# A change to a kernel

A Trainium2 kernel in raw Bass. Each change is traced through the code before it is run; then its result is given, and at the end why.

## The inputs

The reference program's inputs, by name, type and shape:

~~~text
x: float32 [1250, 512]
src: int32 [41250]
dst: int32 [41250]
edge_attr_20: float32 [41250, 20]
edge_attr_3: float32 [41250, 3]
edge_weight: float32 [41250]
L0_gnn_W_in2f_s: float32 [128, 128]
L0_gnn_W_in2f_v: float32 [128, 128]
L0_gnn_Wf1: float32 [20, 128]
L0_gnn_bf1: float32 [128]
L0_gnn_Wf2: float32 [128, 768]
L0_gnn_bf2: float32 [768]
L0_gnn_W1_s: float32 [256, 128]
L0_gnn_W1_v: float32 [256, 128]
L0_gnn_W2_s: float32 [128, 128]
L0_gnn_W2_v: float32 [128, 128]
L0_ffn_Wg: float32 [512, 8]
L0_ffn_W1: float32 [8, 512, 1024]
L0_ffn_b1: float32 [8, 1024]
L0_ffn_W2: float32 [8, 1024, 512]
L0_ffn_b2: float32 [8, 512]
~~~

## The kernel

This version passes the check below. Parts that the changes do not touch are left out, as marked.

~~~python
import math
from contextlib import ExitStack
import numpy as np
import concourse.bass as bass
from concourse import mybir
from concourse.alu_op_type import AluOpType as ALU
F32 = mybir.dt.float32
I32 = mybir.dt.int32
BF16 = mybir.dt.bfloat16
F16 = mybir.dt.float16
ACT = mybir.ActivationFunctionType
AX = mybir.AxisListType
# ... lines 13 to 22 left out
QUAD = 4
TILES = -(-((EDGES + BUCKETS * (P - 1)) // P) // QUAD) * QUAD
QUADS = TILES // QUAD
# ... lines 26 to 40 left out
RING = 3
# ... lines 42 to 44 left out
BODIES = QUADS // RING
# ... lines 46 to 83 left out
def build(nc, x, src, rec_in, w_s, w_v, wf1, bf1, wf2, bf2, w1s, w1v, w2s, w2v,
          wg, wu, bu, wd, bd, out):
    ctx = ExitStack()
    with ctx:
# ... lines 88 to 120 left out
        recs = sb("recs", [P, RING, QUAD, REC])
        rec_t = sb("rec_t", [P, RING, P])
        h_t = sb("h_t", [P, RING, QUAD * P])
        soft = sb("soft", [P, 2, QUAD * P])
# ... lines 125 to 131 left out
        cnt, before, total, off, ends, tiles, upto, base, row_at = (
            h_flat[:, k * BUCKETS:(k + 1) * BUCKETS] for k in range(9))
# ... lines 134 to 146 left out
        wf1_sb = sb("wf1_sb", [P, QUAD, FDIM])
# ... lines 148 to 167 left out
        PS = ctx.enter_context(nc.psum_tensor("PS", [P, 8, 512], F32))
# ... lines 169 to 216 left out
        recs_in = [sem(f"recs_in{r}") for r in range(RING)]
        rows_in = [sem(f"rows_in{g}") for g in range(GRING)]
        t_done = sem("t_done")
        rec_t_ready = sem("rec_t_ready")
        m1_done = sem("m1_done")
        soft_chain = sem("soft_chain")
        ln_ready = sem("ln_ready")
        h_ready = sem("h_ready")
# ... lines 225 to 326 left out
        with nc.Block() as block:
            @block.sync
            def _(sp):
# ... lines 330 to 333 left out
                for to, of in ((w_in[:, 0, :], w_s), (w_in[:, 1, :], w_v),
                               *((wf1_sb[k * REC:k * REC + RBF, k, :], wf1) for k in range(QUAD)),
# ... lines 336 to 356 left out
                for t in range(0, BLOCKS, 2):
                    sp.wait_ge(prod_ready, 8 * QUAD + 2 * QUAD * t)
                    sp.dma_start(x1[:, t:t + 2, :], x.rearrange("(p t) h -> p t h", t=BLOCKS)[:, t:t + 2, :]
                                 ).then_inc(s_x1, 16)
                for part in range(2 * PARTS):
                    sp.wait_ge(prod_ready, (32 + 3 * part) * QUAD)
                    (load_up, load_down)[part // PARTS](sp, 1, 1, part % PARTS)
            @block.gpsimd
            def _(pool):
# ... lines 366 to 401 left out
                def weights():
                    pool.wait_ge(s_small, 16 * (10 + QUAD))
# ... lines 404 to 435 left out
                def gather_record(t):
                    q, k = t // QUAD, t % QUAD
                    if q >= RING:
                        hold(pool, prod_ready, t - RING * QUAD + 1, pool_passed)
                        pool.wait_ge(ohy_ready, t - RING * QUAD + 1)
                    nc.gpsimd.indirect_dma_start(
                        out=recs[:, q % RING, k, :], out_offset=None, in_=rec_d,
                        in_offset=bass.IndirectOffsetOnAxis(ap=inv_i[:, t:t + 1], axis=0)).then_inc(recs_in[q % RING], 16)
                def gather_source(t):
                    q, k = t // QUAD, t % QUAD
                    if k == 0:
                        hold(pool, recs_in[q % RING], 16 * QUAD * (q // RING + 1), pool_passed)
                    if t >= GRING:
                        hold(pool, prod_ready, t - GRING + 1, pool_passed)
                    nc.gpsimd.indirect_dma_start(
                        out=gath[:, t % GRING, :], out_offset=None, in_=table_d,
                        in_offset=bass.IndirectOffsetOnAxis(
                            ap=recs[:, q % RING, k, R_DST:R_DST + 1].bitcast(I32), axis=0)).then_inc(rows_in[t % GRING], 16)
# ... lines 454 to 463 left out
            def _(act):
# ... lines 465 to 467 left out
                                   PS[:, 2 + t % 2, 0:4 * BP].rearrange("p (k n) -> p k n", k=4)).then_inc(s_xte, 1)
                def evacuate_table(t):
                    act.wait_ge(s_tab, t + 1)
                    nc.scalar.copy(tab_sb[0:BP, t, :], PS[0:BP, 6 + t % 2, :]).then_inc(s_tabe, 1)
                def distance(m):
                    j = column(TURNS[m])
                    if m == 0:
                        act.wait_ge(i_name, 1)
                    if m >= FAR:
                        act.wait_ge(i_slot, m - FAR + 1)
                    nc.scalar.activation(far[:, m % FAR, :], iota_h[:, 0:P], ACT.Abs, bias=bucket[:, j:j + 1],
                                         scale=-1.0).then_inc(i_far, 1)
                def slot_one_hot(m):
                    n = TURNS[m]
                    j = column(n)
                    act.wait_ge(i_far, m + 1)
                    if n >= OH_RING:
                        act.wait_ge(i_done, n - OH_RING + 1)
                    nc.scalar.activation(slot_oh[:, n % OH_RING, :], far[:, m % FAR, :], ACT.Relu, bias=name[:, j:j + 1],
                                         scale=minus_name[:, j:j + 1]).then_inc(i_slot, 1)
                def slot_columns(first, last):
                    turns = range(scalars_until(first), scalars_until(last))
                    for m in turns:
                        distance(m)
                        if m > turns[0]:
                            slot_one_hot(m - 1)
                    slot_one_hot(turns[-1])
                act.wait_ge(s_sq, 1)
                nc.scalar.activation(squares[:, 0, :], squares[:, 3, :], ACT.Sqrt).then_inc(s_rt, 1)
                act.wait_ge(s_x, 16)
                for t in range(BLOCKS):
                    nc.scalar.activation(tab_sb[0:BP, t, :], x_sb[0:BP, t, :], ACT.Copy, scale=-1.0 / HID,
                                         accum_out=x_stat[0:BP, 0, t:t + 1]).then_inc(s_mean, 1)
                for t in range(BLOCKS):
                    act.wait_ge(s_mean, t + 1)
                    nc.scalar.activation(tab_sb[0:BP, t, :], x_sb[0:BP, t, :], ACT.Square, bias=x_stat[0:BP, 0, t:t + 1],
                                         accum_out=x_stat[0:BP, 1, t:t + 1]).then_inc(s_mean, 1)
                act.wait_ge(s_var, 1)
                nc.scalar.activation(rstd[0:BP, 1, :], rstd[0:BP, 0, :], ACT.Sqrt).then_inc(s_rt, 1)
                act.wait_ge(s_norm, 1)
                for t in range(BLOCKS):
                    nc.scalar.activation(x_sb[0:BP, t, :], x_sb[0:BP, t, :], ACT.Identity, bias=shift[0:BP, t:t + 1],
                                         scale=rstd[0:BP, 2, t:t + 1]).then_inc(s_xn, 1)
                act.wait_ge(s_cps, 2)
                nc.scalar.copy(c_raw, ps_d[0:96, :]).then_inc(s_cps, 1)
                evacuate_x(0)
                evacuate_x(1)
                for t in range(BLOCKS):
                    slot_columns(BESIDE * t, BESIDE * t + BESIDE // 2)
                    evacuate_table(t)
                    if t + 2 < BLOCKS:
                        evacuate_x(t + 2)
                    slot_columns(BESIDE * t + BESIDE // 2, BESIDE * (t + 1))
                slot_columns(BESIDE * BLOCKS, NCOLS)
                nc.scalar.preload_act_table_set("natural_log_exp_and_others")
                act.wait_ge(s_wready, 2)
                act.sem_inc(rec_t_ready, 1)
                act.wait_ge(s_cps, 4)
                act.wait_ge(s_zero, 16)
                nc.scalar.copy(c_rep[:, :], ps_d).then_inc(s_cps, 1)
                def evacuate_records(q, r):
                    act.wait_ge(t_done, q + 1)
                    nc.scalar.copy(rec_t[:, r, :], ps_t).then_inc(rec_t_ready, 1)
                def size_of_z(q):
                    act.wait_ge(m1_done, q + 1)
                    nc.scalar.activation(soft[:, 0, :], ps_h, ACT.Abs, bias=b1col[:, 0:1]).then_inc(soft_chain, 1)
                def exp_of_z(q):
                    act.wait_ge(soft_chain, 2 * q + 1)
                    nc.scalar.activation(soft[:, 0, :], soft[:, 0, :], ACT.Exp, scale=-1.0).then_inc(soft_chain, 1)
                def log_of_z(q, first=False):
                    act.wait_ge(soft_chain, 2 * q + 2)
                    if not first:
                        act.wait_ge(h_ready, q)
                    nc.scalar.activation(soft[:, 1, :], soft[:, 0, :], ACT.Ln, bias=1.0).then_inc(ln_ready, 1)
                def scaled_one_hots(t, r, k, slot):
                    act.wait_ge(oh_ready, t + 1)
                    for i in range(3):
                        last = nc.scalar.activation(oneh[:, slot, 1 + i, :], oneh[:, slot, 0, :], ACT.Copy,
                                                    scale=recs[:, r, k, R_VEC + i:R_VEC + i + 1])
                    last.then_inc(ohy_ready, 1)
# ... lines 548 to 571 stand in the diff
                    step(r, r)
                with act.Fori(1, BODIES) as i:
# ... lines 574 to 580 stand in the diff
                def newton_rsqrt(out_, v, root, tmp):
                    link(nc.vector.reciprocal(out_, root))
                    link(nc.vector.tensor_tensor(tmp, out_, out_, ALU.mult))
                    link(nc.vector.tensor_tensor(tmp, tmp, v, ALU.mult))
                    link(nc.vector.tensor_scalar(tmp, tmp, -0.5, 1.5, ALU.mult, ALU.add))
                    link(nc.vector.tensor_tensor(out_, out_, tmp, ALU.mult))
                def rounded(out_, in_, scale, shift):
                    link(nc.vector.tensor_scalar(out_, in_, scale, shift, ALU.mult, ALU.add))
                    link(nc.vector.tensor_scalar(out_, out_, MAGIC, None, ALU.add))
                    link(nc.vector.tensor_scalar(out_, out_, MAGIC, None, ALU.subtract))
                tail = slice(NCOLS - TAIL, NCOLS)
                def count_edges():
                    link(nc.vector.tensor_copy(target, src_i))
                    rounded(local, target, 1.0 / BUCKETS, -0.475)
                    link(nc.vector.scalar_tensor_tensor(out=bucket, in0=local, scalar=-float(BUCKETS), in1=target,
                                                        op0=ALU.mult, op1=ALU.add))
                    link(nc.vector.tensor_scalar(bad[:, tail], target[:, tail], NODES - 0.5, INVALID, ALU.is_ge, ALU.mult))
                    link(nc.vector.tensor_tensor(bucket[:, tail], bucket[:, tail], bad[:, tail], ALU.add))
                    for b in range(BUCKETS):
                        link.add(nc.vector.tensor_scalar(by_bucket(masks)[:, b, :], bucket, float(b), None, ALU.is_equal))
                    link.wait()
                    link(nc.vector.tensor_tensor_scan(scan, masks, masks, 0.0, ALU.add, ALU.bypass))
                    link(nc.vector.tensor_copy(ends, by_bucket(scan)[:, :, NCOLS - 1]))
                    link.add(nc.vector.tensor_copy(cnt[:, 0:1], ends[:, 0:1]))
                    link.add(nc.vector.tensor_tensor(cnt[:, 1:], ends[:, 1:], ends[:, :-1], ALU.subtract))
                    link.wait()
                    dve.sem_inc(s_tot, 1)
                def place_buckets():
                    dve.wait_ge(s_base, 1)
                    link(nc.vector.tensor_copy(h_flat[:, BUCKETS:3 * BUCKETS], ps_c))
                    rounded(tiles, total, 1.0 / P, 0.498)
                    link(nc.vector.tensor_tensor_scan(upto, tiles, tiles, 0.0, ALU.add, ALU.bypass))
                    link(nc.vector.tensor_tensor(base, upto, tiles, ALU.subtract))
                    link(nc.vector.tensor_scalar(row_at, base, float(P), -1.0, ALU.mult, ALU.add))
                    link(nc.vector.tensor_tensor(off, before, row_at, ALU.add))
                    link(nc.vector.tensor_tensor(off, off, cnt, ALU.add))
                    link(nc.vector.tensor_tensor(off, off, ends, ALU.subtract))
                def pick_places():
                    at = by_bucket(scan)
                    for b in range(BUCKETS):
                        nc.vector.scalar_tensor_tensor(out=at[:, b, :], in0=at[:, b, :], scalar=off[:, b:b + 1],
                                                       in1=by_bucket(masks)[:, b, :], op0=ALU.add, op1=ALU.mult
                                                       ).then_inc(s_pick, 1)
                def node_scales():
                    v, root, rs = (rstd[0:BP, k, :] for k in range(3))
                    dve.wait_ge(s_mean, 2 * BLOCKS)
                    link(nc.vector.tensor_scalar(v, x_stat[0:BP, 1, :], 1.0 / HID, EPS, ALU.mult, ALU.add))
                    dve.sem_inc(s_var, 1)
                    dve.wait_ge(s_rt, 2)
                    newton_rsqrt(rs, v, root, mv[0:BP, :, 1])
                    link(nc.vector.tensor_tensor(shift[0:BP, :], x_stat[0:BP, 0, :], rs, ALU.mult))
                    dve.sem_inc(s_norm, 1)
                def split_places():
                    tile, slot = target, bucket
                    dve.wait_ge(s_place, 1)
                    link(nc.vector.scalar_tensor_tensor(out=ps_place[:, tail], in0=bad[:, tail], scalar=65536.0,
                                                        in1=ps_place[:, tail], op0=ALU.mult, op1=ALU.add))
                    rounded(tile, ps_place, 1.0 / P, -0.498)
                    link(nc.vector.scalar_tensor_tensor(out=slot, in0=tile, scalar=-float(P), in1=ps_place,
                                                        op0=ALU.mult, op1=ALU.add))
                    dve.sem_inc(i_name, 1)
                def map_tiles():
                    link(nc.vector.tensor_copy(tile_f[:, 0], tile_i[:, :]))
                    link(nc.vector.tensor_tensor(bucket_le, tile_f[:, 0].unsqueeze(2).to_broadcast([P, TCOLS, BUCKETS]),
                                                 upto.unsqueeze(1).to_broadcast([P, TCOLS, BUCKETS]), ALU.is_ge))
                    link(nc.vector.tensor_reduce(tile_f[:, 1], bucket_le, AX.X, ALU.add))
                    link(nc.vector.tensor_scalar(tile_f[:, 1], tile_f[:, 1], BUCKETS - 1.0, float(HID), ALU.min, ALU.mult))
                    dve.sem_inc(s_map, 1)
                def column_one_hots(n):
                    slot, j = n % OH_RING, column(n)
                    if n >= OH_RING:
                        dve.wait_ge(i_done, n - OH_RING + 1)
                    last = nc.vector.tensor_scalar(tile_oh[:, slot, :], iota_h[:, 0:TILES], target[:, j:j + 1], None,
                                                   ALU.is_equal)
                    if not by_scalar(n):
                        last = nc.vector.tensor_scalar(slot_oh[:, slot, :], iota_h[:, 0:P], bucket[:, j:j + 1],
                                                       name[:, j:j + 1], ALU.is_equal, ALU.mult)
                    last.then_inc(i_oh, 1)
                def read_names():
                    part, at = parts[0].bitcast(I32), parts[1].bitcast(I32)
# ... lines 661 to 693 left out
                def hidden(q, r):
                    dve.wait_ge(ln_ready, q + 1)
                    nc.vector.scalar_tensor_tensor(out=h_t[:, r, :], in0=ps_h, scalar=b1col[:, 1:2],
                                                   in1=soft[:, 1, :], op0=ALU.max, op1=ALU.add).then_inc(h_ready, 1)
                def one_hot(t, r, k, slot, body, first=False):
                    rec = recs[:, r, k, :]
                    dve.wait_ge(recs_in[r], 16 * QUAD * body + 16 * QUAD)
# ... lines 701 to 704 left out
                def products(t, r, k, slot, body):
                    g, turn = (QUAD * r + k) % GRING, (QUAD * r + k) // GRING
                    s, v = gath[:, g, 0:FDIM], gath[:, g, FDIM:].rearrange("p (i f) -> p i f", i=3)
                    w = ps_w[slot].rearrange("p (k f) -> p k f", k=4)
                    dve.wait_ge(rows_in[g], body * 32 + 16 * turn + 16)
# ... lines 710 to 724 left out
                def step(q, r, body, ahead=True):
                    nxt, nbody = (r + 1) % RING, body + (r + 1) // RING
                    t = QUAD * q
                    for k in range(QUAD):
                        products(t + k, r, k, k, body)
                    for k in range(QUAD):
                        flush(t + k, k % SRING, first=isinstance(q, int) and q == k == 0)
                        if ahead:
                            one_hot(t + QUAD + k, nxt, k, k, nbody)
                        if k == 1 and ahead:
                            hidden(q + 1, nxt)
                for k in range(QUAD):
                    one_hot(k, 0, k, k, 0, first=True)
                hidden(0, 0)
                for r in range(RING):
                    step(r, r, 0)
                with dve.Fori(1, BODIES) as i:
                    for r in range(RING):
                        step(i * RING + r, r, i)
                for q in range(BODIES * RING, QUADS):
                    step(q, q % RING, q // RING, ahead=q < QUADS - 1)
            @block.tensor
            def _(pe):
# ... lines 748 to 759 left out
                    if t >= 2:
                        pe.wait_ge(s_xte, t - 1)
                    for k in range(4):
                        cols = x_sb[0:BP, t, 0:FDIM] if k == 0 else x_sb[0:BP, t, FDIM + k - 1:HID:3]
                        last = nc.tensor.transpose(PS[:, 2 + t % 2, k * BP:(k + 1) * BP], cols, ident[0:BP, 0:BP])
                    last.then_inc(s_xt, 1)
                def table_block(t):
                    pe.wait_ge(s_xte, t + 1)
                    if t >= 2:
                        pe.wait_ge(s_tabe, t - 1)
                    for k in range(4):
                        last = nc.tensor.matmul(PS[0:BP, 6 + t % 2, k * FDIM:(k + 1) * FDIM],
                                                prod[:, t % 2, k, 0:BP], w_in[:, min(k, 1), :],
                                                start=k == 0, stop=k == 3, skip_group_check=True)
                    last.then_inc(s_tab, 1)
                def add_column(n):
                    slot = n % OH_RING
                    pe.wait_ge(i_oh, n + 1)
                    if by_scalar(n):
                        pe.wait_ge(i_slot, scalars_until(n) + 1)
                    nc.tensor.matmul(ps_inv, slot_oh[:, slot, :], tile_oh[:, slot, :], start=n == 0, stop=n == NCOLS - 1
                                     ).then_inc(i_done, 1)
                transpose_x(0)
                transpose_x(1)
                pe.wait_ge(s_cps, 1)
                nc.tensor.matmul(ps_d[0:96, :], b1rep[:, :], wf2_sb[:, :, :].rearrange("p k f -> p (k f)"),
                                 start=True, stop=True).then_inc(s_cps, 1)
                pe.wait_ge(s_win, 1)
                for t in range(BLOCKS):
                    table_block(t)
                    if t + 2 < BLOCKS:
                        transpose_x(t + 2)
                    for j in range(BESIDE * t, BESIDE * (t + 1)):
                        add_column(j)
                pe.wait_ge(s_tabe, BLOCKS)
                pe.wait_ge(s_xte, BLOCKS)
                pe.wait_ge(s_wready, 2)
                nc.tensor.matmul(ps_d, ones_c[:, :], c_sb[:, :], start=True, stop=True).then_inc(s_cps, 1)
                for bank in ps_w:
                    nc.tensor.matmul(bank, ones_c[:, :], c_sb[:, :], start=True, stop=True).then_inc(seeded, 1)
                pe.wait_ge(s_map, 1)
                for k in range(TCOLS):
                    last = nc.tensor.transpose(PS[0:1, 4, k * P:(k + 1) * P], tile_f[:, 1, k:k + 1], ident[:, :])
                last.then_inc(s_mapped, 1)
                for j in range(BESIDE * BLOCKS, NCOLS):
                    add_column(j)
                pe.wait_ge(s_cps, 5)
                def transpose_records(q, r, body):
                    pe.wait_ge(recs_in[r], 16 * QUAD * body + 16 * QUAD)
                    hold(pe, rec_t_ready, q + 1, pe_passed)
                    nc.tensor.transpose(ps_t, recs[:, r].rearrange("p k c -> p (k c)"), ident[:, :]).then_inc(t_done, 1)
                def first_layer(q, r):
                    pe.wait_ge(rec_t_ready, q + 2)
                    for k in range(QUAD):
                        last = nc.tensor.matmul(ps_h[:, k * P:(k + 1) * P], wf1_sb[:, k, :], rec_t[:, r, :],
                                                start=k == 0, stop=k == QUAD - 1, skip_group_check=True)
                    last.then_inc(m1_done, 1)
                def second_layer(q, r, k, slot):
                    pe.wait_ge(h_ready, q + 1)
                    pe.wait_ge(seeded, QUAD * q + k + 1)
                    nc.tensor.matmul(ps_w[slot], h_t[:, r, k * P:(k + 1) * P],
                                     wf2_sb[:, :, :].rearrange("p k f -> p (k f)"),
                                     start=False, stop=True, skip_group_check=True).then_inc(w_ready, 1)
                def sum_tile(t, slot, bank, first=False):
                    pe.wait_ge(prod_ready, t + 1)
                    pe.wait_ge(ohy_ready, t + 1)
                    if not first:
                        pe.wait_ge(flushed, t - SRING + 1)
                    def plain(half):
                        return nc.tensor.matmul(
                            PS[0:WIDE, bank, half * 2 * FDIM:(half + 1) * 2 * FDIM], oneh[:, slot, 0, :],
                            prod[:, slot, 2 * half:2 * half + 2, :].rearrange("p k f -> p (k f)"),
                            start=half == 0, stop=half == 1, skip_group_check=True)
                    def scaled(i):
                        to = PS[WIDE:P, bank, :].rearrange("p (k f) -> p k f", k=4)[:, i:4:3 - i, :]
                        return nc.tensor.matmul(to, oneh[:, slot, 1 + i, :],
                                                prod[:, slot, P_Q:P_B + i + 1:1 + i, :],
                                                start=i == 0, stop=i == 2, skip_group_check=True)
                    scaled(0)
                    plain(0)
# ... lines 840 to 864 stand in the diff
            to = sums_t[:, at:at + SUMS].rearrange("p (g k n) -> p g k n", g=2, k=4)[:, :, :, b // BLOCKS:b // BLOCKS + 2 * n - 1:2]
            return copy(to, PS[:, bank, :].rearrange("p (k g n) -> p g k n", k=4, g=2)[:, :, :, 0:n])
        with nc.Block() as block:
            @block.sync
            def _(sp):
                sp.wait_ge(n_b, BLOCKS)
                for load in (load_up, load_down):
                    for part in range(PARTS):
                        load(sp, 0, 0, part)
                sp.wait_ge(n_x1, BLOCKS)
                sp.dma_start(out.rearrange("(p t) h -> p t h", t=BLOCKS), x1).then_inc(s_out0, 16)
                sp.wait_ge(n_xn, BLOCKS)
                sp.dma_start(xn_d.rearrange("(p t) h -> p t h", t=BLOCKS), xn).then_inc(s_xnd, 16)
            @block.gpsimd
            def _(pool):
                nc.gpsimd.iota(tok_i[:, 0, :], pattern=[[0, BLOCKS]], base=0, channel_multiplier=1).then_inc(g_tok, 1)
                nc.gpsimd.iota(tok_i[:, 1, :], pattern=[[1, BLOCKS]], base=0, channel_multiplier=0).then_inc(g_tok, 1)
            @block.scalar
            def _(act):
                def scalar_part(t):
                    z = PS[:, 2 + t % 2, 0:BP]
                    act.wait_ge(n_b, t + 1)
                    if t >= 1:
                        act.wait_ge(n_sc, t)
                    nc.scalar.activation(soft[:, 0, 0:BP], z, ACT.Abs, scale=1.0 / math.sqrt(2 * FDIM)).then_inc(n_sp, 1)
                    act.wait_ge(n_sp, 3 * t + 1)
                    nc.scalar.activation(soft[:, 0, 0:BP], soft[:, 0, 0:BP], ACT.Exp, scale=-1.0).then_inc(n_sp, 1)
                    if t >= 2:
                        act.wait_ge(n_c, t - 1)
                    nc.scalar.copy(sv_t[:, t % 2, 1:4, :], PS[:, 2 + t % 2, BP:4 * BP].rearrange("p (k n) -> p k n", k=3)
                                   ).then_inc(n_ve, 1)
                    act.wait_ge(n_sp, 3 * t + 2)
                    nc.scalar.activation(soft[:, 1, 0:BP], soft[:, 0, 0:BP], ACT.Ln, bias=1.0).then_inc(n_sp, 1)
                def even_sums(t):
                    act.wait_ge(n_t, 2 * t + 1)
                    take_sums(nc.scalar.copy, t, (0, 6)[t % 2]).then_inc(n_fa, 1)
                even_sums(0)
                even_sums(1)
                for t in range(BLOCKS):
                    if t + 2 < BLOCKS:
                        even_sums(t + 2)
                    scalar_part(t)
                act.wait_ge(n_x1, BLOCKS + 1)
                nc.scalar.activation(rstd[0:BP, 1, :], rstd[0:BP, 0, :], ACT.Ln).then_inc(n_ln, 1)
                act.wait_ge(n_ln, 1)
                nc.scalar.activation(rstd[0:BP, 2, :], rstd[0:BP, 1, :], ACT.Exp, scale=-0.5).then_inc(n_ln, 1)
                for t in range(BLOCKS):
                    act.wait_ge(n_xt, t + 1)
                    g = t // GROUP
                    if t == 2 * GROUP:
                        act.wait_ge(n_lg, 1)
                    if t == 0:
                        act.wait_ge(n_c, BLOCKS)
                    nc.scalar.copy(xn_t[g % 2][:, :, t % GROUP * BP:(t % GROUP + 1) * BP],
                                   PS[:, t % 2, 0:4 * BP].rearrange("p (k n) -> p k n", k=4)).then_inc(n_xte, 1)
                act.wait_ge(n_z, 1)
                nc.scalar.activation(probs[:, :, :], probs[:, :, :], ACT.Exp).then_inc(n_ez, 1)
            def pos_col(e, t):
                return pos[:, :, :].rearrange("p e t -> p (e t)")[:, bass.ds(e * BLOCKS + t, 1)]
            @block.vector
            def _(dve):
                link = Chain(dve, s_v2)
                def scalar_sums(t):
                    dve.wait_ge(n_sp, 3 * t + 3)
                    if t >= 2:
                        dve.wait_ge(n_c, t - 1)
                    link(nc.vector.tensor_scalar(sv_t[:, t % 2, 0, :], PS[:, 2 + t % 2, 0:BP], 1.0 / math.sqrt(2 * FDIM), 0.0,
                                                 ALU.mult, ALU.max))
                    nc.vector.scalar_tensor_tensor(out=sv_t[:, t % 2, 0, :], in0=sv_t[:, t % 2, 0, :], scalar=-LOG2,
                                                   in1=soft[:, 1, 0:BP], op0=ALU.add, op1=ALU.add).then_inc(n_sc, 1)
                def residual(t):
                    dve.wait_ge(n_c, t + 1)
                    r = PS[0:BP, 4 + t % 2, :]
                    nc.vector.tensor_tensor(x1[:, t, 0:FDIM], x1[:, t, 0:FDIM], r[:, 0:FDIM], ALU.add)
                    v = x1[:, t, FDIM:HID].rearrange("p (d i) -> p i d", i=3)
                    nc.vector.tensor_tensor(v, v, r[:, FDIM:HID].rearrange("p (i d) -> p i d", i=3),
                                            ALU.add).then_inc(n_x1, 1)
                    dve.wait_ge(n_x1, t + 1)
                    link(nc.vector.bn_stats(st[0:BP, t, 0:6], x1[:, t, :]))
                    link(nc.vector.bn_aggr(mv[0:BP, t, :], st[0:BP, t, 0:6]))
# ... lines 945 to 1145 left out
        with nc.Block() as block:
# ... lines 1147 to 1227 left out
            def _(dve):
# ... lines 1229 to 1256 left out
                def biased(e, slot, body):
                    dve.wait_ge(w_bd[slot], 16 * (1 + HALVES) * body + 16 * (1 + HALVES))
# ... lines 1259 to 1282 left out
            def _(pe):
                pe.sem_inc(f_tx, 8)
                pe.sem_inc(f_dn, 6)
                def transpose_rows(e, slot, body, k):
                    if k == 0:
                        for c in range(RCH):
                            pe.wait_ge(f_rows[slot][c], 16 * body + 16)
# ... lines 1290 to 1304 left out
                def layer_one(e, slot, body, ahead):
                    pe.wait_ge(w_up[slot], 16 * PARTS * body + 16 * PARTS)
                    pe.wait_ge(f_txe, HK * e + HK + 2)
                    for f in range(FK):
# ... lines 1309 to 1313 left out
                        if ahead is not None and f >= FK - HK:
                            transpose_rows(e + 1, 1 - slot, ahead, f - (FK - HK))
                def layer_two(e, slot, body):
                    pe.wait_ge(w_dn[slot], 16 * PARTS * body + 16 * PARTS)
# ... lines 1318 to 1332 left out
                def expert(e, slot, body, ahead, listed=True):
                    layer_one(e, slot, body, ahead)
                    if listed:
                        list_of(e + 2)
                    layer_two(e, slot, body)
# ... lines 1338 to 1374 left out
~~~

## The check

Each version is built for the chip and then run in the instruction-level simulator with its race detector on. The run must end, and the outputs must be finite and agree with the reference within bounds. A version can fail by a data race, a semaphore race, a deadlock, NaN or inf, wrong values, a read of memory that it has not written, or a refusal by the build. The simulator fills memory that was never written with NaN and refuses most reads of bytes that still belong to an earlier tile.

## Change 1, to the kernel above

~~~diff
--- before.py
+++ after.py
@@ -548,24 +548,27 @@
                 def seed(t, slot):
                     act.wait_ge(prod_ready, t - PRING + 1)
                     nc.scalar.copy(ps_w[slot], c_rep[:, :]).then_inc(seeded, 1)
-                def step(q, r, ahead=True):
+                def step(q, r, left=2):
                     nxt, t = (r + 1) % RING, QUAD * q + QUAD
-                    if not ahead:
+                    if left < 1:
                         return
-                    evacuate_records(q + 1, nxt)
-                    seed(t, 0)
-                    seed(t + 1, 1)
                     size_of_z(q + 1)
                     exp_of_z(q + 1)
+                    seed(t, 0)
+                    log_of_z(q + 1)
+                    seed(t + 1, 1)
                     seed(t + 2, 2)
-                    log_of_z(q + 1)
                     seed(t + 3, 3)
-                    for k in range(QUAD):
+                    scaled_one_hots(t, nxt, 0, 0)
+                    if left >= 2:
+                        evacuate_records(q + 2, (r + 2) % RING)
+                    for k in range(1, QUAD):
                         scaled_one_hots(t + k, nxt, k, k)
                 evacuate_records(0, 0)
                 size_of_z(0)
                 exp_of_z(0)
                 log_of_z(0, first=True)
+                evacuate_records(1, 1)
                 for k in range(QUAD):
                     scaled_one_hots(k, 0, k, k)
                 for r in range(RING):
@@ -574,7 +577,7 @@
                     for r in range(RING):
                         step(i * RING + r, r)
                 for q in range(BODIES * RING, QUADS):
-                    step(q, q % RING, ahead=q < QUADS - 1)
+                    step(q, q % RING, left=QUADS - 1 - q)
             @block.vector
             def _(dve):
                 link = Chain(dve, s_v)
@@ -840,25 +843,25 @@
                     scaled(1)
                     plain(1).then_inc(s_done, 1)
                     scaled(2).then_inc(s_done, 1)
-                def step(q, r, body, ahead=True):
-                    nxt = (r + 1) % RING
+                def step(q, r, body, left=2):
+                    if left >= 1:
+                        first_layer(q + 1, (r + 1) % RING)
                     for k in range(QUAD):
                         second_layer(q, r, k, k)
-                        if k == 1 and ahead:
-                            transpose_records(q + 1, nxt, body + (r + 1) // RING)
-                    if ahead:
-                        first_layer(q + 1, nxt)
                     for k in range(QUAD):
                         sum_tile(QUAD * q + k, k, k % SRING, first=isinstance(q, int) and q == 0 and k < SRING)
+                        if k == 1 and left >= 2:
+                            transpose_records(q + 2, (r + 2) % RING, body + (r + 2) // RING)
                 transpose_records(0, 0, 0)
                 first_layer(0, 0)
+                transpose_records(1, 1, 0)
                 for r in range(RING):
                     step(r, r, 0)
                 with pe.Fori(1, BODIES) as i:
                     for r in range(RING):
                         step(i * RING + r, r, i)
                 for q in range(BODIES * RING, QUADS):
-                    step(q, q % RING, q // RING, ahead=q < QUADS - 1)
+                    step(q, q % RING, q // RING, left=QUADS - 1 - q)
         def take_sums(copy, b, bank):
             n = -(-(NODES - b) // BUCKETS)
             at = b % BLOCKS * SUMS
~~~

### Trace

1. Hunks in order.
- Scalar `step`: `ahead` becomes `left`. `size_of_z`, `exp_of_z` and `log_of_z` of q+1 move to the front, among the `seed` calls. `evacuate_records` takes q+2 and follows the first `scaled_one_hots`. Touches `ps_t`, `rec_t`, `ps_h`, `soft`, `ps_w`, `oneh`; `t_done`, `rec_t_ready`, `m1_done`, `soft_chain`, `ln_ready`, `h_ready`, `seeded`, `prod_ready`, `oh_ready`.
- Scalar prologue: adds `evacuate_records(1, 1)`.
- Scalar tail: `left=QUADS - 1 - q`.
- Tensor `step`: `first_layer(q + 1)` moves to the front. `transpose_records(q + 2)` moves behind `sum_tile` k=1. Touches `ps_h`, `ps_t`, `recs`, `recs_in`.
- Tensor prologue: adds `transpose_records(1, 1, 0)`.
- Tensor tail: `left=QUADS - 1 - q`.

2. Loop bounds. The `Fori` bodies use the default `left=2`, up to q = 3·BODIES−1, so quad 3·BODIES+1 is transposed and must exist. That needs QUADS mod 3 = 2. EDGES and BUCKETS are left out, so QUADS cannot be computed from the printed lines. The passing code needs QUADS mod 3 ≥ 1, since it fetched q+1 in the loop. `products` waits for `body * 32 + 16 * turn + 16`, which gives GRING = 6 (12 tiles, two turns) and says nothing of QUADS. The point stays open.

3. `ps_t`. Does a transpose overwrite `ps_t` before the previous copy? `transpose_records(q)` holds on `rec_t_ready >= q + 1`. The semaphore starts at 1 from `act.sem_inc(rec_t_ready, 1)`, and evacuation j brings it to j+2. Transpose 1 needs 2, which is evacuation 0. Transpose q+2 needs q+3, which is evacuation q+1. Evacuation j waits for `t_done >= j + 1`. Both directions stay ordered.

4. `rec_t` slots. Evacuation q+2 writes slot (q+2)%3, last read by `first_layer(q-1)`. The scalar engine has already passed `m1_done >= q + 2` in `size_of_z(q + 1)`. The Trainium skill, TensorE page, states that matmuls complete in program order, so that read is finished. `first_layer(q + 1)` waits for `rec_t_ready >= q + 3`, evacuation q+1, issued in scalar step q−1 or the prologue. Slot reuse is safe.

5. `recs` slot and count for q+2. For q=1: slot 0, body 0+1, wait `recs_in[0] >= 128`, the second fill of four DMAs at 16. This is quad 3, as intended. `gather_record(t)` for quad q+2 needs `prod_ready` and `ohy_ready` up to tile 4(q−1)+3, and those come from step q−1. The interleaving of `gather_record` with `gather_source` on the pool queue (lines 454 to 463) is left out. If the records of q+2 were issued after rows that depend on `prod_ready` of late tiles in quad q, those products precede all `sum_tile` work on the vector queue, so no cycle appears in the printed lines.

6. `ps_h`: writer `first_layer`, readers `size_of_z` (scalar) and `hidden` (vector, `in0=ps_h`). One region serves all quads. What orders `first_layer(q + 1)` after `hidden(q)`?
- Old order: `second_layer(q, ...)` ran first and contains `pe.wait_ge(h_ready, q + 1)`. `hidden(q)` raises `h_ready` to q+1. So the write followed the read. `size_of_z(q)` was covered through `ln_ready`.
- New order: `first_layer(q + 1)` stands before that wait. Its only own wait is `pe.wait_ge(rec_t_ready, q + 2)` with argument q+1, that is q+3.

7. Trip q=0. The tensor queue runs `transpose_records(0)`, `first_layer(0)`, `transpose_records(1)`, then `first_layer(1)`, which waits for `rec_t_ready >= 3`, evacuation 1. On the scalar queue `evacuate_records(1, 1)` follows `log_of_z(0, first=True)`, which skips `h_ready`. The waits passed before evacuation 1 are `t_done`, `m1_done >= 1`, `soft_chain >= 2` and the earlier prologue ones. `soft_chain >= 1` covers the Abs read of `ps_h`. Nothing covers `hidden(0, 0)`. It starts only after `ln_ready >= 1`, and it stands behind four `one_hot` calls on the vector queue. No tensor-queue wait before `first_layer(1)` names `h_ready` or any vector semaphore raised after `hidden(0, 0)`. So the four matmuls of `first_layer(1)` write `ps_h` with no order against the vector read in `hidden(0, 0)`. The Trainium skill, PSUM page, says a TensorE write and a VectorE read on one bank and quadrant collide and the hardware does not arbitrate. This is a write against an unordered read.

8. Trip q=1. `first_layer(2)` waits for `rec_t_ready >= 4`, evacuation 2, in scalar step 0. Before it the scalar engine passed:
- `h_ready >= 1` in `log_of_z(1)`, which covers `hidden(0)` only;
- `prod_ready` for tiles 0 to 3 through the seeds;
- `oh_ready >= 5` in `scaled_one_hots(4, ...)`.

On the vector queue, step 0 runs products 0–3, `flush(0)`, `one_hot(4)`, `flush(1)`, `one_hot(5)`, then `hidden(1)` at k==1. `one_hot(4)` precedes `hidden(1)`, so `oh_ready >= 5` does not cover it. The tensor queue's own waits in step 0 are `h_ready >= 1`, `prod_ready <= 4`, `ohy_ready <= 4` and `flushed` for earlier tiles, and none reaches `hidden(1)`. The same gap holds here.

9. Middle and last trips. For any q, evacuation q+1 follows `oh_ready >= 4q + 1`, while `hidden(q)` follows `one_hot(4q + 1)`, count 4q+2. The chain falls short by two vector instructions on every trip, up to the last `first_layer(QUADS - 1)`.

10. Could a deadlock come first? Tensor step 0: `first_layer(1)` needs evacuation 1, which needs transpose 1, already issued. `second_layer(0, k)` needs `seeded >= k + 1`, given by the prologue matmuls, and `h_ready >= 1`. Scalar step 0: `size_of_z(1)` needs `m1_done >= 2`, which is issued first. `seed(4, 0)` needs products of tile 0, which need `second_layer(0, 0)`, reachable. `scaled_one_hots(4)` needs `one_hot(4)` after `flush(0)`, after `sum_tile(0)`, whose `ohy_ready` comes from the prologue. Evacuation 2 needs transpose 2, after `sum_tile(1)`, which needs only `prod_ready` and `ohy_ready` of 2. Tensor step 1 then gets `rec_t_ready >= 4`. The chain advances with no cycle.

11. `soft`. `size_of_z(q + 1)` rewrites `soft[:, 0, :]`, last read by `log_of_z(q)`. For q=0 the order formerly came through `m1_done` behind `h_ready`. That link is now gone, but the order stays: `first_layer(q + 1)` still waits for evacuation q+1, issued after `log_of_z(q)`, before it raises `m1_done`. `log_of_z(q + 1)` still waits for `h_ready >= q + 1` before overwriting `soft[:, 1, :]`.

12. Seeds. `seed` keeps its `prod_ready` wait and its slot order 0, 1, 2, 3, so `seeded` counts still match `QUAD * q + k + 1`. No new operand, shape or allocation is added, so nothing in the diff invites a refusal.

13. Weighing. The unordered pair `first_layer(1)` and `hidden(0, 0)` on `ps_h` exists on every schedule at the first trip and repeats on each trip. It comes before any tail overrun from step 2, which is only possible and would show at the end. Wrong values would be a consequence of it. The forecast is a data race on `ps_h`, reported at the first step.

Verdict before the run: it fails with a data race (chance of passing: 4 in 100).

### Result

The version failed with a data race.

~~~text
PsumBankConflict: PSUM bank conflict (core 0): PE WRITE(PS) and the earlier DVE READ(PS) both use PSUM bank 4, partitions 0-31, and nothing orders them: the earlier instruction is DVE instruction #596 and engine PE is only synchronized with DVE instructions through #591.
Prior Instruction I-6230 : DVE TensorScalarPtr wait:S[ln_ready]>=1 out=[dt.float32@h_t_set:[[1536, 128], [1, 512]]] in=[dt.float32@PS_set+2048:[[4096, 128], [1, 512]], dt.float32@b1col_set+1:[[4, 128], [1, 1]], dt.float32@soft_set+512:[[1024, 128], [1, 512]]] op0=AluOpType.max reverse0=False op1=AluOpType.add reverse1=False apply_transpose=False is_tensor_scalar_addr=False is_scalar_tensor_tensor=True is_tensor_tensor_scan=False negate_second_output=False  update:S[h_ready]++1
Current Instruction I-8207 :  PE Matmult wait:S[rec_t_ready]>=3 out=[dt.float32@PS_set+2048:[[4096, 128], [1, 128]]] in=[dt.float32@rec_t_set+128:[[384, 128], [1, 128]], dt.float32@wf1_sb_set:[[512, 128], [1, 128]]] start_tensor_calc=True stop_tensor_calc=False tile_size=(128, 128) tile_position=(0, 0) 
~~~

## Trying a fix

Step 7 found it: DVE instruction #596, waiting for `ln_ready` >= 1, is `hidden(0, 0)` reading `ps_h` in bank 4; the PE write waiting for `rec_t_ready` >= 3 is `first_layer(1)`, synchronized with DVE only through #591. `step` must wait for `h_ready` first.

~~~diff
--- before.py
+++ after.py
@@ -846,4 +846,5 @@
                 def step(q, r, body, left=2):
                     if left >= 1:
+                        pe.wait_ge(h_ready, q + 1)
                         first_layer(q + 1, (r + 1) % RING)
                     for k in range(QUAD):
~~~

`hidden(q)` raises `h_ready` to q+1, so each overwrite of `ps_h` now follows its reader; through `m1_done` this also orders reuse of `soft[:, 0, :]`. `hidden(q)` needs only work of tensor step q−1 or the prologue, so no cycle appears. The main risk is the default `left=2`: unless QUADS mod 3 is 2, the loop can ask for a missing quad. The left-out pool order is a smaller risk. Chance of passing: 80 in 100.

The patched version passed the check.

The passing run confirms that the order which step 7 found missing was the fault; the patched version was not run on a chip. The patch cures the fault and keeps the change. `first_layer(q + 1)` now starts only after `hidden(q)`, which one `ps_h` bank requires. Where `left >= 1`, the same wait in `second_layer` has become redundant. The pass also met the forecast's doubts about `left=2` and the left-out pool order, without showing that order.

## Why change 1 failed

The Trainium skill, PSUM page, gives the rule: two engines on one bank and quadrant must be kept apart by a semaphore. On a chip an overlap raises `PSUM_COLLISION`, and the colliding reads mostly return wrong data; a late `hidden(q)` would also read quad q+1's values. Before the change, `second_layer(q, ...)` waited for `h_ready` ahead of `first_layer(q + 1, nxt)`.

The trace in hindsight. Step 7 decided it and named the reported pair; step 6 found the lost `h_ready` wait. Three steps hold false details, none of which changes step 7's finding. Step 5 says the counts for tile 4(q−1)+3 come from step q−1, but `ohy_ready` for that quad comes from scalar step q−2 or the prologue, and `sum_tile` runs on the tensor queue, not the vector queue. Step 8's list of the tensor waits in step 0 omits `rec_t_ready`, `seeded` and `recs_in`. Step 9 counts two vector instructions on every trip. From q=1 on, two calls stand between `one_hot(4q)` and `hidden(q)`, a `flush` and a `one_hot`, whose instructions are not all printed; at q=0 evacuation 1 comes before any `oh_ready` wait in the scalar loop of `scaled_one_hots`.

Step 2 rested on left-out constants. The patched version keeps those loop bounds and passed, which by step 2's arithmetic points to QUADS mod 3 of 2. Step 5 also rested on the left-out pool order, and steps 8 and 10, in what they say the seeds wait for, on the unprinted PRING. The same pass shows no deadlock or seed fault in the simulator.

The `soft[:, 0, :]` reuse of step 11 has its old link again in the patched version: `m1_done >= q + 2` follows `h_ready >= q + 1`, which follows `log_of_z(q)`. The gaps on later trips, steps 8 and 9, are not in the message, which reports the first trip, and they rest on the unprinted SRING being at least 2.

To carry over. When a matmul is moved earlier in a software-pipelined step, list the waits of the calls it jumps over. Check that every earlier access by another engine to its PSUM bank and quadrant is still covered by a semaphore the tensor queue passes before the write.
